# A change to a kernel

A Trainium2 kernel in raw Bass. Each change is traced through the code before it is run; then its result is given, and at the end why.

## The inputs

From the reference program:

~~~python
kernel_name = 'mk_metaformer_d2_conv_nhwc256_r4_c0e1d2'
~~~

The reference program's inputs, by name, type and shape:

~~~text
x: float32 [32, 16, 16, 64]
L0_conv_w1: float32 [3, 3, 64, 64]
L0_conv_b1: float32 [64]
L0_conv_w2: float32 [3, 3, 64, 64]
L0_conv_b2: float32 [64]
L0_ffn_router_w: float32 [8, 64]
L0_ffn_w1: float32 [8, 64, 64]
L0_ffn_b1: float32 [8, 64]
L0_ffn_w2: float32 [8, 64, 64]
L0_ffn_b2: float32 [8, 64]
L1_conv_Wd: float32 [8, 64, 64]
L1_conv_Wc: float32 [64, 512]
L1_conv_bc: float32 [64]
L1_ffn_Wr: float32 [64, 8]
L1_ffn_br: float32 [8]
L1_ffn_W1: float32 [8, 64, 64]
L1_ffn_b1: float32 [8, 64]
L1_ffn_g1: float32 [8, 64]
L1_ffn_be1: float32 [8, 64]
L1_ffn_m1: float32 [8, 64]
L1_ffn_v1: float32 [8, 64]
L1_ffn_W2: float32 [8, 64, 64]
L1_ffn_b2: float32 [8, 64]
L1_ffn_g2: float32 [8, 64]
L1_ffn_be2: float32 [8, 64]
L1_ffn_m2: float32 [8, 64]
L1_ffn_v2: float32 [8, 64]
L1_ffn_Wo: float32 [8, 64, 64]
L1_ffn_bo: float32 [8, 64]
~~~

## The kernel

This version passes the check below. Parts that the changes do not touch are left out, as marked.

~~~python
from contextlib import ExitStack
import concourse.bass as bass
from concourse import mybir
ALU = mybir.AluOpType
ACT = mybir.ActivationFunctionType
AX = mybir.AxisListType
F32 = mybir.dt.float32
F32R = mybir.dt.float32r
P = 128
B, H, W, C = 32, 16, 16, 64
E = 8
T = 4
NP = B // 2
KP = E // 2
CH = P * T
NB = NP // 2
T2 = 2 * T
NG = 4
GP = NP // NG
M = H * W
PADH, PADW = H + 2, W + 2
EPS_C, EPS_T, EPS_BN = 1e-6, 1e-5, 1e-3
ROUNDS = 3
DIRECTIONS = [(0, -1), (1, -1), (1, 0), (1, 1), (0, 1), (-1, 1), (-1, 0), (-1, -1)]
VECS = ["L1_ffn_b1", "L1_ffn_g1", "L1_ffn_be1", "L1_ffn_m1", "L1_ffn_v1",
        "L1_ffn_b2", "L1_ffn_g2", "L1_ffn_be2", "L1_ffn_m2", "L1_ffn_v2"]
ROW = {name: KP * n for n, name in enumerate(VECS)}
ROW_GB1 = KP * len(VECS)
ROW_GB2 = ROW_GB1 + 1
ROW_BC = ROW_GB1 + 2
ROW_ROUTER = ROW_GB1 + 4
ROW_B1 = ROW_ROUTER + E
NROWS = ROW_B1 + E
def wait(eng, sem, value):
    if isinstance(value, int) and value <= 0:
        return
    eng.wait_ge(sem, value)
def rep(ap, axis, n):
    shape = list(ap.shape)
    shape[axis] = n
    return ap.broadcast_to(shape)
def metaformer_kernel(nc, a, out):
    ctx = ExitStack()
    with ctx:
        def sb(name, shape, dt=F32):
            return ctx.enter_context(nc.sbuf_tensor(name, shape, dt))
        sems = {}
        def sem(name):
            sems[name] = ctx.enter_context(nc.semaphore(name))
            return sems[name]
        pair = [ctx.enter_context(nc.psum_tensor(f"pair{i}", [P, 2, 512], F32)) for i in range(4)]
        bank = [pair[i // 2][:, i % 2, :] for i in range(8)]
# ... lines 53 to 58 left out
        spread = [xs_ffn[:, :, :].rearrange("p e n -> p (e n)").rearrange("p (e i n) -> p e i n", e=E, i=2),
                  hid[:, :, :, :, :].rearrange("p a b c n -> p (a b c n)").rearrange("p (e i n) -> p e i n", e=E, i=2)]
        ident = sb("ident", [P, P])
        two_ident15 = sb("two_ident15", [P, C])
        same_img = sb("same_img", [P, P])
# ... lines 64 to 111 left out
        YZ = sb("YZ", [P, NP, 2, C])
# ... lines 113 to 131 left out
        both = sb("both", [P, T2 * E])
        cw = sb("cw", [P, T2 * E])
        cT = sb("cT", [T2 * E, 2, P])
        c_dram = nc.dram_tensor("c_dram", [NB, 2, E, CH], F32)
        xp = sb("xp", [P, 2, PADH, 2, PADW])
# ... lines 137 to 156 left out
        S = sem
# ... lines 158 to 218 left out
        tok_T = S("tok_T")
        tok_T_copied = S("tok_T_copied")
        logits_done = S("logits_done")
        route_step = S("route_step")
        route_tanh = S("route_tanh")
        c_T = S("c_T")
        bias_in = S("bias_in")
        c_copied = S("c_copied")
        c_written = S("c_written")
        c_spread = [S(f"c_spread{k}") for k in range(KP)]
# ... lines 229 to 271 left out
        def blk(t, b):
            return t[:, bass.ds(2 * b, 2), :].rearrange("p i (t c) -> p (i t) c", c=C)
        STEPS = 2 * ROUNDS
        def ns_group(n):
            return 2 * (n // STEPS) + n % 2
        def ns_last(n):
            return n % STEPS >= STEPS - 2
        def z_moves(n):
            return sum(not ns_last(m) for m in range(n))
        GRAM_BANK, Y0_BANK = (0, 1, 6, 6), (2, 3, 6, 6)
        HP = NP // 2
        COL_ZU, COL_W, COL_C1, COL_C2 = 0, 2 * NP, 4 * NP, 6 * NP
        COL_VECS = 8 * NP
        def halves(j):
            return slice(C * j, C * (j + 1))
        def on_diag(t, gr, j):
            return t[halves(j), GP * gr:GP * (gr + 1), halves(j)]
        block = ctx.enter_context(nc.Block())
        @block.sync
        def _(sp):
# ... lines 292 to 329 left out
            for b in range(NB):
                sp.wait_ge(c_copied, b + 1)
                sp.dma_start(c_dram.ap()[b].rearrange("h e (r n) -> (h e r) n", r=T), cT[:, b % 2, :]).then_inc(c_written, 16)
                sp.wait_ge(c_written, 16 * (b + 1))
                for k in range(KP):
# ... lines 335 to 344 left out
        W_GATE, W_VEC, W_MOE, W_CONV, W_FFN = 32, 16 * (len(VECS) + 10), 16 * 12, 48, 16 * 12
        def pair_of(product, n):
            if product == "layer1":
                at = 2 * n - 1 + max(0, (n - 3) // 4) if n else 0
            elif product == "layer2":
                at = 2 * n + 2 + max(0, (n - 2) // 4)
            else:
                at = 9 * n + 13
            return pair[(3, 1, 0)[at % 3]]
        @block.gpsimd
        def _(pool):
# ... lines 356 to 361 left out
            g.memset(b2m[:, :, :], 0.0).then_inc(zeroed, 1)
            g.memset(ident[:, :], 0.0).then_inc(consts, 1)
            g.memset(two_ident15[:, :], 0.0).then_inc(consts, 1)
            g.memset(two_ident[:, :], 0.0).then_inc(consts, 1)
# ... lines 366 to 375 left out
            def fill(tile, value, base, pattern):
                return g.affine_select(out=tile, in_=tile, compare_op=ALU.not_equal, fill=value, base=base,
                                       pattern=pattern, channel_multiplier=1)
            fill(ident[:, :], 1.0, 0, [[-1, P]]).then_inc(consts, 1)
            n = 21
            for tile, value, step in ((two_ident, 1.0, (0, -C)), (two_ident15, 1.5, (0, -C)), (half_mean, 1.0 / B, (0, -C, C))):
# ... lines 382 to 390 left out
            def tok_rstd(gr):
                pool.wait_ge(tok_mean_var, gr + 1)
                wait(pool, tok_rstd_ready, gr)
                g.tensor_scalar(veps[:, :], mv2[:, gr % 2, :, 1], EPS_C, None, ALU.add).then_inc(tok_var_eps, 1)
                pool.wait_ge(tok_var_eps, gr + 1)
                wait(pool, tok_normed, gr)
                g.tensor_tensor(rstd[:, :], veps[:, :], neg_half[:, :], ALU.pow).then_inc(tok_rstd_ready, 1)
            def centre_rows(gr):
                pool.wait_ge(row_mean, gr + 1)
                wait(pool, rows_T, 2 * (gr - 1))
                wait(pool, row_squares, GP * (gr - 1))
                g.tensor_tensor(xcc[gr % 2][:, :, :], xn[:, GP * gr:GP * (gr + 1), :],
                                rep(rmean[:, gr % 2, :].rearrange("p (n o) -> p n o", o=1), 2, M), ALU.subtract).then_inc(rows_centred, 1)
# ... lines 404 to 437 left out
            def moe_x1(b):
                if b >= NB:
                    return
                pool.wait_ge(gate_ready, 1 if b < NB // 2 else 2)
                gx = blk(xn, b).rearrange("p (i t) c -> p i t c", t=T)
                gb = rep(gate[:, 2 * b:2 * b + 2, :].rearrange("p i (o c) -> p i o c", o=1), 2, T)
                g.tensor_tensor(gx, gx, gb, ALU.mult).then_inc(gated, 1)
                pool.wait_ge(gated, b)
                g.tensor_tensor(blk(x, b), blk(x, b), blk(xn, b), ALU.add).then_inc(x1_ready, 1)
            def moe_rstd(b):
                if b >= NB:
                    return
                pool.wait_ge(moe_mean_var, b + 1)
                wait(pool, moe_rstd_ready, b)
                g.tensor_scalar(veps[:, 0:T2], mv[:, 0:T2, 1], EPS_T, None, ALU.add).then_inc(moe_var_eps, 1)
                pool.wait_ge(moe_var_eps, b + 1)
                wait(pool, moe_normed, b)
                g.tensor_tensor(rstd[:, 0:T2], veps[:, 0:T2], neg_half[:, 0:T2], ALU.pow).then_inc(moe_rstd_ready, 1)
            def moe_sub(b):
                if b >= NB:
                    return
                pool.wait_ge(moe_normed, b)
                g.tensor_tensor(xc[:, :, :], blk(x, b), rep(mv[:, 0:T2, 0].rearrange("p (n o) -> p n o", o=1), 2, C),
                                ALU.subtract).then_inc(moe_centred, 1)
            def moe_mult(b):
                if b >= NB:
                    return
                pool.wait_ge(moe_centred, b + 1)
                pool.wait_ge(moe_rstd_ready, b + 1)
                pool.wait_ge(tok_T, b - 1)
                pool.wait_ge(moe_residual, b - 1)
                g.tensor_tensor(xnb[:, b % 2].rearrange("p (t i) c -> p t i c", i=2), xc[:, :, :].rearrange("p (i t) c -> p t i c", i=2),
                                rep(rstd[:, 0:T2].rearrange("p (i t o) -> p t i o", i=2, o=1), 3, C), ALU.mult).then_inc(moe_normed, 1)
            def moe_resid(b):
                if b >= NB:
                    return
                pool.wait_ge(moe_normed, b + 1)
                xb = blk(x, b).rearrange("p (i t) c -> p t i c", i=2)
                g.tensor_tensor(xb, xb, xnb[:, b % 2].rearrange("p (t i) c -> p t i c", i=2), ALU.add).then_inc(moe_residual, 1)
# ... lines 477 to 497 left out
            def ln_scale(st, b):
                pool.wait_ge(ln_var_ready[st], b + 1)
                wait(pool, ln_normed[st], b - 1)
                g.tensor_tensor(ln_rstd[:, st, b % 2, :], ln_var[:, st, b % 2, :], neg_half[:, 0:T2], ALU.pow).then_inc(ln_rstd_ready[st], 1)
# ... lines 502 to 527 left out
        def _(dve):
            v = nc.vector
            def over(col, n, c=C):
                return rep(col.rearrange("p (n o) -> p n o", o=1), 2, c)
# ... lines 532 to 548 left out
            def tok_sub(gr):
                xg = x[:, GP * gr:GP * (gr + 1), :].rearrange("p i (t c) -> p (i t) c", c=C)
                ng = xn[:, GP * gr:GP * (gr + 1), :].rearrange("p i (t c) -> p (i t) c", c=C)
                dve.wait_ge(tok_mean_var, gr + 1)
                v.tensor_tensor(ng, xg, over(mv2[:, gr % 2, :, 0], 16), ALU.subtract).then_inc(tok_centred, 1)
# ... lines 554 to 578 left out
            def diagonals(n):
                gr = ns_group(n)
                dve.wait_ge(ns_YZ_copied, n + 1)
                for j in range(2):
                    last = v.tensor_copy(on_diag(Zd, gr, j), YZ[halves(j), GP * gr:GP * (gr + 1), 1, :])
                last.then_inc(ns_Z_on_diag, 1)
            def row_sums(gr):
                gs = slice(GP * gr, GP * (gr + 1))
                dve.wait_ge(ns_YZ_copied, STEPS * (gr // 2) + STEPS - 1 + gr % 2)
                v.tensor_reduce(u_sum[:, gs], YZ[:, gs, 0, :], AX.X, ALU.add).then_inc(u_summed, 1)
                dve.wait_ge(u_summed, gr + 1)
                own = rep(same_img[:, 0:P:C].rearrange("p (o n) -> p o n", o=1), 1, GP)
                v.tensor_tensor(u_own[:, gs, :], over(u_sum[:, gs], GP, 2), own, ALU.mult).then_inc(u_split, 1)
            def moe_stat(b, t):
                if b >= NB:
                    return
                if t == 0:
                    wait(dve, x1_ready, b)
                    wait(dve, moe_mean_var, b)
                v.bn_stats(stats[:, t, :], blk(x, b)[:, t, :]).then_inc(moe_slot_stats, 1)
            def moe_aggr(b):
                dve.wait_ge(moe_slot_stats, T2 * (b + 1))
                wait(dve, moe_var_eps, b)
                wait(dve, moe_centred, b)
                for t in range(T2):
                    last = v.bn_aggr(mv[:, t, :], stats[:, t, :])
                last.then_inc(moe_mean_var, 1)
            def moe_stats(b):
                for t in range(T2):
                    moe_stat(b, t)
                moe_aggr(b)
            def moe_sub(b):
                dve.wait_ge(moe_mean_var, b + 1)
                wait(dve, moe_normed, b)
                v.tensor_tensor(xc[:, :, :], blk(x, b), over(mv[:, 0:T2, 0], T2), ALU.subtract).then_inc(moe_centred, 1)
            def moe_mult(b):
                u = b % 2
                dve.wait_ge(moe_rstd_ready, b + 1)
                dve.wait_ge(moe_centred, b + 1)
                wait(dve, moe_residual, b - 1)
                wait(dve, tok_T, b - 1)
                v.tensor_tensor(xnb[:, u].rearrange("p (t i) c -> p t i c", i=2), xc[:, :, :].rearrange("p (i t) c -> p t i c", i=2),
                                rep(rstd[:, 0:T2].rearrange("p (i t o) -> p t i o", i=2, o=1), 3, C), ALU.mult).then_inc(moe_normed, 1)
            ROUTE = 16
            def route(b, part, ahead=NB):
# ... lines 624 to 628 left out
                TT = v.tensor_tensor
                def step(n, after):
                    dve.wait_ge(route_step, base + after)
                if part == 0:
                    dve.wait_ge(logits_done, b + 1)
                    v.tensor_reduce(mx(0), by_e(lg), AX.X, ALU.max).then_inc(route_step, 1)
                    moe_stat(ahead, 0)
                    step(2, 1)
                    TT(by_e(raw1), by_e(lg), bc(mx(0)), ALU.is_equal).then_inc(route_step, 1)
                    moe_stat(ahead, 1)
                    step(3, 2)
                    TT(raw1, raw1, rank[:, :], ALU.mult).then_inc(route_step, 1)
                    moe_stat(ahead, 2)
                    step(4, 3)
                    v.tensor_reduce(mx(2), by_e(raw1), AX.X, ALU.max).then_inc(route_step, 1)
                    moe_stat(ahead, 3)
                    step(5, 4)
                    TT(by_e(one1[:, :]), by_e(raw1), bc(mx(2)), ALU.is_equal).then_inc(route_step, 1)
                    moe_stat(ahead, 4)
                    step(6, 5)
                    v.scalar_tensor_tensor(out=tmp, in0=one1[:, :], scalar=-3.0e38, in1=lg, op0=ALU.mult, op1=ALU.add).then_inc(route_step, 1)
                    moe_stat(ahead, 5)
                    step(7, 6)
                    v.tensor_reduce(mx(1), by_e(tmp), AX.X, ALU.max).then_inc(route_step, 1)
                    step(8, 7)
                    wait(dve, route_tanh, b)
                    TT(mx(4), mx(1), mx(0), ALU.subtract).then_inc(route_step, 1)
                    TT(by_e(one2), by_e(tmp), bc(mx(1)), ALU.is_equal).then_inc(route_step, 1)
                if part == 1:
                    step(10, 9)
                    TT(one2, one2, rank[:, :], ALU.mult).then_inc(route_step, 1)
                    moe_stat(ahead, 6)
                    step(11, 10)
                    v.tensor_reduce(mx(3), by_e(one2), AX.X, ALU.max).then_inc(route_step, 1)
                    moe_stat(ahead, 7)
                    step(12, 11)
                    TT(by_e(one2), by_e(one2), bc(mx(3)), ALU.is_equal).then_inc(route_step, 1)
                    step(13, 12)
                    TT(diff, one2, one1[:, :], ALU.subtract).then_inc(route_step, 1)
                    TT(both[:, :], one1[:, :], one2, ALU.add).then_inc(route_step, 1)
                if part == 2:
                    dve.wait_ge(route_tanh, b + 1)
                    step(15, 14)
                    TT(by_e(diff), by_e(diff), bc(mx(5)), ALU.mult).then_inc(route_step, 1)
                    step(16, 15)
                    wait(dve, c_T, b)
                    TT(cw[:, :], diff, both[:, :], ALU.add).then_inc(route_step, 1)
            def moe_add(b):
                dve.wait_ge(moe_y_back, b + 1)
                dve.wait_ge(moe_residual, b + 1)
                xb = x[:, 2 * b:2 * b + 2, :].rearrange("p i n -> p (i n)")
                v.tensor_tensor(xb, xb, bank[7 if b == NB - 1 else 6], ALU.add).then_inc(moe_added, 1)
            def moe_scale(b, k):
                N = KP * b + k
                dve.wait_ge(c_spread[k], 32 * (b + 1))
                dve.wait_ge(hidden_gelu, 2 * N + 2)
                wait(dve, second_done, N - 1)
                v.tensor_tensor(scaled[:, N % 2].rearrange("p u i n -> p i u n"),
                                pair[N % 2][:, :, :].rearrange("p i (u n) -> p i u n", u=2),
                                spread[b % 2][:, 2 * k:2 * k + 2, :, :].rearrange("p u i n -> p i u n"), ALU.mult).then_inc(hidden_scaled, 1)
# ... lines 689 to 699 left out
            def ln_vars(st, b):
                dve.wait_ge(ln_squared[st], b + 1)
                dve.wait_ge(ln_eps, st + 1)
                wait(dve, ln_rstd_ready[st], b - 1)
                v.tensor_reduce(ln_var[:, st, b % 2, :], ln_sq[st], AX.X, ALU.add).then_inc(ln_var_ready[st], 1)
            def ln_mult(st, b):
                dve.wait_ge(ln_rstd_ready[st], b + 1)
                wait(dve, ffn_T if st else mix_T, b - 1)
                xc_ = ln_c[:, st, b % 2].rearrange("p (i t) c -> p t i c", i=2)
                rs_ = rep(ln_rstd[:, st, b % 2, :].rearrange("p (i t o) -> p t i o", i=2, o=1), 3, C)
                v.tensor_tensor(ln_x[:, st, b % 2].rearrange("p (t i) c -> p t i c", i=2), xc_, rs_,
                                ALU.mult).then_inc(ln_last_normed if st else ln_normed[0], 1)
            def mix_add(b):
                dve.wait_ge(mix_back_done, b + 1)
                xb = x[:, 2 * b:2 * b + 2, :].rearrange("p i n -> p (i n)")
                v.tensor_tensor(xb, xb, bank[7], ALU.add).then_inc(mix_added, 1)
            def ns_t(n):
                gr = ns_group(n)
                dve.wait_ge(ns_ZY, n + 1)
                for j in range(2):
                    p = bank[gr % 2][halves(j), 0:GP * C].rearrange("p (i c) -> p i c", c=C)
                    i15 = rep(two_ident15[halves(j), :].rearrange("p (o n) -> p o n", o=1), 1, GP)
                    last = v.scalar_tensor_tensor(out=on_diag(Td, gr, j), in0=p, scalar=-0.5, in1=i15, op0=ALU.mult, op1=ALU.add)
                last.then_inc(ns_T_ready, 1)
            def y_terms(h):
                hs = slice(HP * h, HP * (h + 1))
                dve.wait_ge(u_summed, 2 * h + 2)
                for j in range(2):
                    v.tensor_scalar(yv[:, 1, hs, j], u_sum[halves(j), hs], 1.5 / C, None, ALU.mult).then_inc(y_terms_ready, 1)
                dve.wait_ge(root_trace, 1)
                for j in range(2):
                    v.tensor_copy(yv[:, 0, hs, j], root[halves(j), hs]).then_inc(y_terms_ready, 1)
            def z_columns(h):
                hs = slice(HP * h, HP * (h + 1))
                dve.wait_ge(zu_done, h + 1)
                for j in range(2):
                    c0 = COL_ZU + 2 * HP * h + j
                    v.tensor_copy(z_own[halves(j), hs, j], bank[4][0:C, c0:c0 + 2 * HP - 1:2]).then_inc(zu_split, 1)
# ... lines 738 to 746 left out
            def gate_rows(h):
                hs = slice(HP * h, HP * (h + 1))
                dve.wait_ge(conv2_tanh, h + 1)
                for j in range(2):
                    v.tensor_scalar(gsig[halves(j), hs], g2[:, hs, j], 0.5, 0.5, ALU.mult, ALU.add).then_inc(gate_rows_ready, 1)
                dve.wait_ge(gate_rows_ready, 3 * h + 2)
                v.tensor_tensor(gspread[:, hs, :], over(gsig[:, hs], HP), rep(two_ident[:, :].rearrange("p (o c) -> p o c", o=1), 1, HP),
                                ALU.mult).then_inc(gate_rows_ready, 1)
# ... lines 755 to 888 left out
            def rstep(n, ins):
                ins.then_inc(rt_vector, 1)
# ... lines 891 to 913 left out
            def spread_in(k):
                dve.wait_ge(rt_spread, k + 1)
                v.tensor_copy(wspread[:, k].rearrange("p u t n -> p (u t n)"), bank[4][:, :]).then_inc(rt_copied_vector, 1)
# ... lines 917 to 922 left out
                else:
                    dve.wait_ge(rt_copied_vector, k // 2 + 1)
                for u in range(2):
                    h = pair_of("layer2", n)[:, u, :].rearrange("p (j n) -> p j n", j=2)
                    w = rep(wspread[:, k, u].rearrange("p (o t) n -> p o (t n)", o=1), 1, 2)
                    v.scalar_tensor_tensor(out=hid2[:, n % 2, u, :].rearrange("p (j n) -> p j n", j=2), in0=h,
                                           scalar=neg_shift2[:, k, u:u + 1], in1=w, op0=ALU.max, op1=ALU.mult).then_inc(layer2_scaled, 1)
            def ffn_add(b):
                dve.wait_ge(ffn_y_back, b + 1)
                dve.wait_ge(const_added, b + 1)
                xb = x[:, 2 * b:2 * b + 2, :].rearrange("p i n -> p (i n)")
                v.tensor_tensor(xb, xb, pair_of("back", b)[:, 0, :], ALU.add).then_inc(ffn_added, 1)
            spread_in(0)
            dve.wait_ge(neg_shift_dup, 4)
            ffn_scale(0)
            spread_in(2)
            dve.wait_ge(rt_tensor, 5)
            rstep(R_CTAB, v.tensor_copy(ctab[:, :], bank[4][:, 0:T * C]))
            for n in range(1, KP * NB):
                ffn_scale(n)
                if n > KP and n % KP == 1:
                    ffn_add(n // KP - 1)
            ffn_add(NB - 1)
        @block.scalar
        def _(act_e):
            s = nc.scalar
            def z_diagonals(gr):
                act_e.wait_ge(Z0_ready, gr + 1)
                act_e.wait_ge(diag_zero, 1)
                for j in range(2):
                    last = s.activation(on_diag(Zd, gr, j), YZ[halves(j), GP * gr:GP * (gr + 1), 1, :], ACT.Copy)
                last.then_inc(Z0_on_diag, 1)
            def first_y(gr):
                act_e.wait_ge(Y0_done, gr + 1)
                s.activation(YZ[:, GP * gr:GP * (gr + 1), 0, :], bank[Y0_BANK[gr]][:, 0:GP * C].rearrange("p (i c) -> p i c", c=C),
                             ACT.Copy).then_inc(Y0_copied, 1)
            def squares_and_rows(gr):
                act_e.wait_ge(rows_centred, gr + 1)
                for i in range(GP):
                    if gr or i:
                        act_e.wait_ge(row_squares, GP * gr + i)
                    s.activation(sqj[:, :], xcc[gr % 2][:, i, :], ACT.Square,
                                 accum_out=sumsq[:, GP * gr + i:GP * gr + i + 1]).then_inc(row_squares, 1)
                for c in range(2):
                    act_e.wait_ge(rows_T, 2 * gr + c + 1)
                    wait(act_e, gram_done, gr)
                    s.activation(xT[:, c, :], bank[4 + c][:, :], ACT.Copy).then_inc(rows_T_copied, 1)
            def ns_copy(n):
                gr = ns_group(n)
                act_e.wait_ge(ns_TYTZ, n + 1)
                s.activation(YZ[:, GP * gr:GP * (gr + 1), :, :].rearrange("p i s c -> p (i s c)"), bank[2 + gr % 2][:, :],
                             ACT.Copy).then_inc(ns_YZ_copied, 1)
            def gate_relu(h):
                cs_ = slice(2 * HP * h, 2 * HP * (h + 1))
                act_e.wait_ge(conv1_done, h + 1)
                s.activation(g1[:, cs_], bank[4][0:C, COL_C1 + 2 * HP * h:COL_C1 + 2 * HP * (h + 1)], ACT.Relu,
                             bias=cols[0:C, ROW_GB1:ROW_GB1 + 1]).then_inc(conv1_relu, 1)
            def gate_tanh(h):
                cs_ = slice(2 * HP * h, 2 * HP * (h + 1))
                act_e.wait_ge(conv2_done, h + 1)
                act_e.wait_ge(cols_ready, 2)
                s.activation(g2[:, :, :].rearrange("p i j -> p (i j)")[:, cs_], bank[4][0:C, COL_C2 + 2 * HP * h:COL_C2 + 2 * HP * (h + 1)],
                             ACT.Tanh, scale=0.5, bias=half_gb2[:, 0:1]).then_inc(conv2_tanh, 1)
            def gate_out(h):
                act_e.wait_ge(gate_in_psum, h + 1)
                s.activation(gate[:, HP * h:HP * (h + 1), :].rearrange("p i c -> p (i c)"), bank[5][:, :], ACT.Copy).then_inc(gate_ready, 1)
            squares_and_rows(0)
            squares_and_rows(1)
            z_diagonals(0)
            first_y(0)
            squares_and_rows(2)
            z_diagonals(1)
            first_y(1)
            z_diagonals(2)
            first_y(2)
            ns_copy(0)
            ns_copy(1)
            squares_and_rows(3)
            ns_copy(2)
            ns_copy(3)
            z_diagonals(3)
            first_y(3)
            ns_copy(4)
            ns_copy(5)
            act_e.wait_ge(cols_ready, 1)
            act_e.wait_ge(consts_v, 2)
            for i in range(2):
                s.activation(router[halves(i), i, :], cols[halves(i), ROW_ROUTER:ROW_B1], ACT.Copy).then_inc(router_ready, 1)
            act_e.wait_ge(consts, 30)
            s.activation(sel[:, :, :], sel_f[:, :, :], ACT.Copy).then_inc(w_hi, 1)
            ns_copy(6)
            act_e.wait_ge(conv_wT, 1)
            s.activation(wdT[:, :, 0, :], bank[6][0:C, :].rearrange("p (d c) -> p d c", d=8), ACT.Copy).then_inc(conv_wTs, 1)
            ns_copy(7)
            gate_relu(0)
            s.activation(wdT[:, :, 1, :], bank[6][0:C, :].rearrange("p (d c) -> p d c", d=8), ACT.Copy).then_inc(conv_wTs, 1)
            gate_tanh(0)
            ns_copy(8)
            s.activation(wcT[:, :, :].rearrange("p d c -> p (d c)"), bank[7][0:C, :], ACT.Copy).then_inc(conv_wTs, 1)
            ns_copy(9)
            gate_out(0)
            ns_copy(10)
            ns_copy(11)
            def evac_x(b):
                act_e.wait_ge(tok_T, b + 1)
                wait(act_e, hidden_done, KP * (b - 2))
                s.activation(xs[:, b % 3, :], bank[6], ACT.Copy).then_inc(tok_T_copied, 1)
            def tanh(b):
                act_e.wait_ge(route_step, 16 * b + 8)
                wait(act_e, route_step, 16 * (b - 1) + 15)
                s.activation(m12[:, 5, :], m12[:, 4, :], ACT.Tanh, scale=0.5).then_inc(route_tanh, 1)
            def c_copy(b):
                act_e.wait_ge(c_T, b + 1)
                wait(act_e, c_written, 16 * (b - 1))
                wait(act_e, second_done, KP * (b - 2) + 1)
                s.activation(cT[:, b % 2, :], bank[7][0:T2 * E, P:2 * P], ACT.Copy, scale=0.5).then_inc(c_copied, 1)
            def evac_y(b):
                act_e.wait_ge(second_done, KP * (b + 1))
                wait(act_e, moe_y_back, b)
                s.activation(yTs[:, :].rearrange("p (h n) -> p h n", h=2), pair[2][:, :, 0:2 * P], ACT.Copy).then_inc(moe_y_copied, 1)
            def gelu(b, k):
                N = KP * b + k
                act_e.wait_ge(hidden_done, N + 1)
                for u in range(2):
                    h = pair[N % 2][:, :, 2 * P * u:2 * P * (u + 1)]
                    e = ROW_B1 + 2 * k + u
                    s.activation(h, h, ACT.Gelu, bias=cols[:, e:e + 1]).then_inc(hidden_gelu, 1)
            def ln_square(st, b):
                act_e.wait_ge(ln_centred[st], b + 1)
                wait(act_e, ln_var_ready[st], b)
                s.activation(ln_sq[st][:, :, 0:C], ln_c[:, st, b % 2], ACT.Square, scale=0.125).then_inc(ln_squared[st], 1)
            def mix_pad(b):
                act_e.wait_ge(mix_T, b + 1)
                wait(act_e, conv_done, b - 1)
                src = bank[6][:, :].rearrange("p (t i r w) -> p i r w t", t=T, i=2, r=H)
                for j in range(2):
                    dst = xp[:, b % 2, 1:H + 1, j, 1:W + 1].rearrange("p r (w t) -> p r w t", t=T)
                    last = s.activation(dst, src[:, j], ACT.Copy)
                last.then_inc(mix_padded, 1)
            def mix_bias(b):
                act_e.wait_ge(conv_done, b + 1)
                wait(act_e, mix_back_done, b - 1)
                for i in range(2):
                    src = pair[2 * (b % 2)][:, i, 0:2 * P].rearrange("p (r j q u) -> p u j r q", r=H, j=2, u=2)
                    for u in range(2):
                        last = s.activation(cvs[:, b % 2, i, u, :].rearrange("p (j r q) -> p j r q", j=2, r=H), src[:, u], ACT.Identity,
                                            bias=cols[:, ROW_BC:ROW_BC + 1])
                last.then_inc(conv_copied, 1)
            def ffn_in(b):
                act_e.wait_ge(ffn_T, b + 1)
                s.activation(xs_ffn[:, b, :], bank[2 + b % 2][:, :], ACT.Copy).then_inc(ffn_T_copied, 1)
            act_e.wait_ge(conv_v, 1)
            s.activation(vconv[:, :, :], bank[7][:, :].rearrange("p (d o) -> p d o", d=8), ACT.Copy).then_inc(conv_vs, 1)
            gate_relu(1)
            gate_tanh(1)
            evac_x(0)
            evac_x(1)
            gate_out(1)
            tanh(0)
            c_copy(0)
            for b in range(NB):
                gelu(b, 0)
                if b == 0:
                    tanh(1)
                if b + 2 < NB:
                    evac_x(b + 2)
                if b == NB - 1:
                    ln_square(0, 0)
                gelu(b, 1)
                if b:
                    evac_y(b - 1)
                if b + 1 < NB:
                    c_copy(b + 1)
                gelu(b, 2)
                if b == NB - 1:
                    ln_square(0, 1)
                gelu(b, 3)
                if b + 2 < NB:
                    tanh(b + 2)
            act_e.wait_ge(consts_v, 1)
            mix_pad(0)
            evac_y(NB - 1)
            ln_square(0, 2)
            for b in range(NB + 3):
                if b + 1 < NB:
                    mix_pad(b + 1)
                if b + 3 < NB:
                    ln_square(0, b + 3)
                if b < NB:
                    mix_bias(b)
                if 1 <= b < NB + 1:
                    ln_square(1, b - 1)
                if b == NB - 1:
                    s.activation(fm[:, 3, :], neg_half[:, 0:T], ACT.Exp).then_inc(rt_exp_table, 1)
                if b >= 3:
                    ffn_in(b - 3)
            def first_relu(n):
                k = n % KP
                act_e.wait_ge(layer1_done, n + 1)
                wait(act_e, layer2_done, n - 1)
                s.activation(hid1[:, n % 2, :, :], pair_of("layer1", n)[:, :, :], ACT.Relu, scale=bn1[:, 0, k:k + 1],
                             bias=bn1[:, 1, k:k + 1]).then_inc(layer1_relu, 1)
            def evac_f(b):
                act_e.wait_ge(layer3_done, KP * (b + 1))
                wait(act_e, ffn_y_back, b)
                s.activation(yTf[:, :, :], pair[2][:, :, 0:2 * P], ACT.Copy).then_inc(ffn_y_copied, 1)
            act_e.wait_ge(bn_step, 11)
            first_relu(0)
            act_e.wait_ge(rt_vector, R_SUB)
            s.activation(fl[:, 2], fl[:, 1], ACT.Exp).then_inc(rt_scalar, 1)
            first_relu(1)
            act_e.wait_ge(rt_tensor, 4)
            s.activation(wT[:, :], bank[1][0:2 * E, :], ACT.Copy).then_inc(rt_scalar, 1)
            for i in range(2):
                act_e.wait_ge(rt_spread, 2 * i + 2)
                s.activation(wspread[:, 2 * i + 1].rearrange("p u t n -> p (u t n)"), bank[5][:, :], ACT.Copy).then_inc(rt_copied_scalar, 1)
            for n in range(2, KP * NB):
                first_relu(n)
                if n > KP and n % KP == 1:
                    evac_f(n // KP - 1)
            evac_f(NB - 1)
        @block.tensor
        def _(pe):
            t = nc.tensor
            def rows_out(gr):
                pe.wait_ge(rows_centred, gr + 1)
                wait(pe, rows_T_copied, 2 * gr)
                for c in range(2):
                    for i in range(GP):
                        last = t.transpose(bank[4 + c][:, P * i:P * (i + 1)], xcc[gr % 2][:, i, P * c:P * (c + 1)], ident[:, :])
                    last.then_inc(rows_T, 1)
                pe.wait_ge(row_squares, GP * (gr + 1))
# ... lines 1155 to 1157 left out
            def gram(gr):
                pe.wait_ge(rows_T_copied, 2 * gr + 2)
                if gr == 3:
                    pe.wait_ge(Y0_copied, gr)
                for i in range(GP):
                    cs_ = slice(P * i, P * (i + 1))
                    for c in range(2):
                        last = t.matmul(bank[GRAM_BANK[gr]][:, cs_], xT[:, c, cs_], xT[:, c, cs_], start=(c == 0), stop=(c == 1))
                last.then_inc(gram_done, 1)
            def first_product(gr):
                pe.wait_ge(Z0_on_diag, gr + 1)
                for i in range(GP):
                    k = GP * gr + i
                    last = t.matmul(bank[Y0_BANK[gr]][:, C * i:C * (i + 1)], Zd[:, k, :], Ac[:, k, :], start=True, stop=True)
                last.then_inc(Y0_done, 1)
            def prod_p(n):
                gr = ns_group(n)
                pe.wait_ge(Y0_copied, gr + 1)
                if n % STEPS >= 2:
                    pe.wait_ge(ns_YZ_copied, n - 1)
                    pe.wait_ge(ns_Z_on_diag, z_moves(n - 1))
                wait(pe, ns_T_ready, n - 1)
                for i in range(GP):
                    k = GP * gr + i
                    last = t.matmul(bank[gr % 2][:, C * i:C * (i + 1)], Zd[:, k, :], YZ[:, k, 0, :], start=True, stop=True)
                last.then_inc(ns_ZY, 1)
            def prod_yz(n):
                gr = ns_group(n)
                pe.wait_ge(ns_T_ready, n + 1)
                wait(pe, ns_YZ_copied, n - 1)
                for i in range(GP):
                    k = GP * gr + i
                    last = t.matmul(bank[2 + gr % 2][:, P * i:P * (i + 1)], Td[:, k, :],
                                    YZ[:, k, :, :].rearrange("p s c -> p (s c)"), start=True, stop=True)
                last.then_inc(ns_TYTZ, 1)
            def z_times_u(h):
                for i in range(HP * h, HP * (h + 1)):
                    pe.wait_ge(u_split, i // GP + 1)
                    last = t.matmul(bank[4][0:C, COL_ZU + 2 * i:COL_ZU + 2 * i + 2], YZ[:, i, 1, :], u_own[:, i, :], start=True, stop=True)
                last.then_inc(zu_done, 1)
            def y_times_zu(h):
                pe.wait_ge(zu_split, 2 * h + 2)
                for i in range(HP * h, HP * (h + 1)):
                    last = t.matmul(bank[4][0:C, COL_W + 2 * i:COL_W + 2 * i + 2], YZ[:, i, 0, :], z_own[:, i, :], start=True, stop=True)
                last.then_inc(yzu_done, 1)
            def gate_conv1(h):
                pe.wait_ge(y_ready, 2 * h + 2)
                pe.wait_ge(w_gate, W_GATE)
                t.matmul(bank[4][0:C, COL_C1 + 2 * HP * h:COL_C1 + 2 * HP * (h + 1)], gw1[:, :],
                         yv[:, 3, HP * h:HP * (h + 1), :].rearrange("p i j -> p (i j)"), start=True, stop=True).then_inc(conv1_done, 1)
            def gate_conv2(h):
                cs_ = slice(2 * HP * h, 2 * HP * (h + 1))
                pe.wait_ge(conv1_relu, h + 1)
                t.matmul(bank[4][0:C, COL_C2 + 2 * HP * h:COL_C2 + 2 * HP * (h + 1)], gw2[:, :], g1[:, cs_],
                         start=True, stop=True).then_inc(conv2_done, 1)
            def gate_spread(h):
                pe.wait_ge(gate_rows_ready, 3 * h + 3)
                wait(pe, gate_ready, h)
                t.matmul(bank[5][:, :], same_img[:, :], gspread[:, HP * h:HP * (h + 1), :].rearrange("p i c -> p (i c)"),
                         start=True, stop=True).then_inc(gate_in_psum, 1)
            pe.wait_ge(consts, 30)
            rows_out(0)
            gram(0)
            rows_out(1)
            gram(1)
            first_product(0)
            rows_out(2)
            prod_p(0)
            gram(2)
            first_product(1)
            prod_p(1)
            first_product(2)
            prod_yz(0)
            prod_yz(1)
            rows_out(3)
            prod_p(2)
            prod_p(3)
            gram(3)
            prod_yz(2)
            prod_yz(3)
            pe.wait_ge(w_vec, W_VEC)
            pe.wait_ge(rows_T_copied, 2 * NG)
            t.transpose(bank[4][:, COL_VECS:COL_VECS + NROWS], vec_rows[:, :], ident[0:NROWS, 0:NROWS]).then_inc(vecs_ready, 1)
            prod_p(4)
            prod_p(5)
            first_product(3)
            prod_yz(4)
            prod_yz(5)
            prod_p(6)
            prod_p(7)
            prod_yz(6)
            pe.wait_ge(cols_ready, 1)
            z_times_u(0)
            pe.wait_ge(w_conv, W_CONV)
            pe.wait_ge(trace_all, 1)
            for k in range(4):
                t.transpose(bank[6][0:C, P * k:P * (k + 1)], wd[:, k, :], ident[:, :])
            for d in range(8):
                last = t.transpose(bank[7][0:C, C * d:C * (d + 1)], wc[:, d, :], ident[0:C, 0:C])
            last.then_inc(conv_wT, 1)
            prod_yz(7)
            y_times_zu(0)
            prod_p(8)
            gate_conv1(0)
            prod_p(9)
            gate_conv2(0)
            prod_yz(8)
            prod_yz(9)
            gate_spread(0)
            prod_p(10)
            prod_p(11)
            prod_yz(10)
            prod_yz(11)
            pe.wait_ge(bn_step, 10)
            pe.wait_ge(conv_wTs, 3)
            for k in range(KP):
                last = t.transpose(bank[6][:, P * k:P * (k + 1)], rep(bn2[:, 0, k:k + 1], 1, P), ident[:, :])
            last.then_inc(s2_spread, 1)
            for d in range(8):
                last = t.matmul(bank[7][:, C * d:C * (d + 1)],
                                wdT[:, d, :, :].rearrange("p o c -> p (o c)"),
                                wcT[:, d, :], start=True, stop=True)
            last.then_inc(conv_v, 1)
            z_times_u(1)
            y_times_zu(1)
            def moe_x(b):
                pe.wait_ge(moe_normed, b + 1)
                wait(pe, tok_T_copied, b)
                wait(pe, moe_added, b - 3)
                for j in range(T):
                    last = t.transpose(bank[6][:, P * j:P * (j + 1)], xnb[:, b % 2, 2 * j:2 * j + 2, :].rearrange("p i c -> p (i c)"), ident[:, :])
                last.then_inc(tok_T, 1)
            def moe_logits(b):
                pe.wait_ge(tok_T_copied, b + 1)
                wait(pe, c_copied, b)
                o = bank[7][:, 0:T2 * E].rearrange("p (h e i u) -> p h u i e", h=2, e=E, i=2)
                for j in range(T):
                    last = t.matmul(o[:, j // 2, j % 2], xs[:, b % 3, P * j:P * (j + 1)], router[:, :, :], start=True, stop=True)
                last.then_inc(logits_done, 1)
            def moe_c(b):
                pe.wait_ge(route_step, 16 * (b + 1))
                t.transpose(bank[7][0:T2 * E, P:2 * P], cw[:, :], ident[:, :]).then_inc(c_T, 1)
            def moe_first(b, k):
                N = KP * b + k
                wait(pe, hidden_scaled, N - 1)
                if k == 0:
                    pe.wait_ge(tok_T_copied, b + 1)
                for u in range(2):
                    e = 2 * k + u
                    for i in range(2):
                        for th in range(2):
                            last = t.matmul(pair[N % 2][halves(th), i, 2 * P * u:2 * P * (u + 1)], w1f[halves(i), C * e:C * (e + 1)],
                                            xs[halves(i), b % 3, 2 * P * th:2 * P * (th + 1)], start=True, stop=True)
                last.then_inc(hidden_done, 1)
            def moe_bias(b):
                wait(pe, moe_y_copied, b)
                pe.wait_ge(c_copied, b + 1)
                for th in (1, 0):
                    for u in range(2):
                        for i in range(2):
                            last = t.matmul(pair[2][halves(i), th, P * u:P * (u + 1)], b2m[:, 4 * th + 2 * i + u, :], cT[:, b % 2, :],
                                            start=(u == 0), stop=False)
                    if th:
                        last.then_inc(bias_in, 1)
            def moe_second(b, k):
                N = KP * b + k
                if k == 0:
                    moe_bias(b)
                pe.wait_ge(hidden_scaled, N + 1)
                for u in range(2):
                    for th in range(2):
                        if k == 0 and u == 0 and th:
                            pe.wait_ge(bias_in, b + 1)
                        for i in range(2):
                            last = t.matmul(pair[2][halves(i), th, 0:2 * P], w2[halves(th), 2 * k + u, :], scaled[halves(th), N % 2, u, i, :],
                                            start=False, stop=(k == KP - 1 and u == 1))
                last.then_inc(second_done, 1)
            def moe_back(b):
                pe.wait_ge(moe_y_copied, b + 1)
                wait(pe, tok_T_copied, min(b + 3, NB))
                if b == NB - 1:
                    pe.wait_ge(c_copied, NB)
                o = bank[7 if b == NB - 1 else 6].rearrange("p (i t c) -> p t i c", i=2, t=T)
                for j in range(T):
                    last = t.transpose(o[:, j], yTs[:, P * j:P * (j + 1)], ident[:, :])
                last.then_inc(moe_y_back, 1)
            def mix_x(b):
                pe.wait_ge(ln_normed[0], b + 1)
                wait(pe, mix_padded, b)
                if b == 0:
                    pe.wait_ge(moe_added, NB - 1)
                for j in range(T):
                    last = t.transpose(bank[6][:, P * j:P * (j + 1)], ln_x[:, 0, b % 2, 2 * j:2 * j + 2, :].rearrange("p i c -> p (i c)"), ident[:, :])
                last.then_inc(mix_T, 1)
            def ffn_x(b):
                if b < NB - 1:
                    pe.wait_ge(ln_normed[1], b + 1)
                else:
                    pe.wait_ge(ln_last_normed, 1)
                wait(pe, ffn_T_copied, b - 1)
                o = bank[2 + b % 2].rearrange("p (j t n) -> p t j n", j=2, t=T)
                for j in range(T):
                    last = t.transpose(o[:, j], ln_x[:, 1, b % 2, 2 * j:2 * j + 2, :].rearrange("p i c -> p (i c)"), ident[:, :])
                last.then_inc(ffn_T, 1)
            def mix_conv(b):
                pe.wait_ge(mix_padded, b + 1)
                wait(pe, conv_copied, b - 1)
                if b == 1:
                    pe.wait_ge(moe_added, NB)
                rows = [xp[halves(i), b % 2].rearrange("p r j w -> p (r j) w") for i in range(2)]
                for d, (dx, dy) in enumerate(DIRECTIONS):
                    for i in range(2):
                        src = rows[i][:, 2 * (1 - dy):2 * (1 - dy + H), 1 - dx:1 - dx + W].rearrange("p a (q h u) -> p h a q u", h=2, u=2)
                        for half in range(2):
                            last = t.matmul(pair[2 * (b % 2)][halves(half), i, 0:2 * P], vconv[halves(i), d, :], src[:, half],
                                            start=(d == 0), stop=(d == 7))
                last.then_inc(conv_done, 1)
            def mix_back(b):
                pe.wait_ge(conv_copied, b + 1)
                wait(pe, mix_added, b)
                o = bank[7].rearrange("p (i h u c) -> p i u h c", i=2, h=2, u=2)
                for i in range(2):
                    for u in range(2):
                        last = t.transpose(o[:, i, u], cvs[:, b % 2, i, u, :], ident[:, :])
                last.then_inc(mix_back_done, 1)
            gate_conv1(1)
            pe.wait_ge(f2_scaled, 2)
            moe_x(0)
            gate_conv2(1)
            pe.wait_ge(conv_vs, 1)
            pe.wait_ge(router_ready, 2)
            moe_logits(0)
            moe_x(1)
            gate_spread(1)
            pe.wait_ge(w_moe, W_MOE)
            pe.wait_ge(ns_YZ_copied, 2 * STEPS)
            moe_first(0, 0)
            moe_first(0, 1)
            pe.wait_ge(gate_ready, 2)
            pe.wait_ge(conv2_tanh, 2)
            moe_c(0)
            moe_logits(1)
            for b in range(NB):
                if b:
                    moe_first(b, 0)
                    moe_second(b - 1, 2)
                if b + 2 < NB:
                    moe_x(b + 2)
                if b:
                    moe_first(b, 1)
                    moe_second(b - 1, 3)
                if b + 1 < NB:
                    moe_c(b + 1)
                moe_first(b, 2)
                moe_second(b, 0)
                if b:
                    moe_back(b - 1)
                if b + 2 < NB:
                    moe_logits(b + 2)
                moe_first(b, 3)
                moe_second(b, 1)
            mix_x(0)
            moe_second(NB - 1, 2)
            moe_second(NB - 1, 3)
            moe_back(NB - 1)
            pe.wait_ge(hidden_gelu, 8 * NB)
            pe.wait_ge(hidden_scaled, KP * NB)
            for b in range(NB + 1):
                if b + 1 < NB:
                    mix_x(b + 1)
                if b < NB:
                    mix_conv(b)
                if b >= 1:
                    mix_back(b - 1)
                if b >= 3:
                    ffn_x(b - 3)
            pe.wait_ge(b2_sel, 4)
            for k in range(KP):
                last = t.matmul(bank[4][0:2 * E, 0:C], b2sel[:, k, :, :].rearrange("p s e -> p (s e)"), fo[:, k, :],
                                start=(k == 0), stop=(k == KP - 1))
            last.then_inc(rt_tensor, 1)
            def ffn1(n):
                b, k = n // KP, n % KP
                if k == 0:
                    pe.wait_ge(ffn_T_copied, b + 1)
                if n > KP and k == 0:
                    pe.wait_ge(ffn_added, b - 1)
                elif n > KP and k == 3:
                    pe.wait_ge(layer1_relu, n)
                else:
                    wait(pe, layer2_scaled, 2 * (n - 2))
                for r in range(2):
                    for u in range(2):
                        e = 2 * k + u
                        last = t.matmul(pair_of("layer1", n)[halves(u), r, :], f1f[halves(r), C * e:C * (e + 1)], xs_ffn[halves(r), b, :],
                                        start=True, stop=True)
                last.then_inc(layer1_done, 1)
            def ffn2(n):
                k = n % KP
                pe.wait_ge(layer1_relu, n + 1)
                if n > KP and k == 2:
                    pe.wait_ge(layer2_scaled, 2 * n)
                for u in range(2):
                    for r in range(2):
                        last = t.matmul(pair_of("layer2", n)[halves(r), u, :], f2[halves(u), k, :], hid1[halves(u), n % 2, r, :],
                                        start=True, stop=True)
                last.then_inc(layer2_done, 1)
            def ffn3(n):
                b, k = n // KP, n % KP
                if k == 0:
                    wait(pe, ffn_y_copied, b)
                pe.wait_ge(layer2_scaled, 2 * n + 2)
                for u in range(2):
                    for r in range(2):
                        for half in range(2):
                            last = t.matmul(pair[2][halves(half), r, 0:2 * P], fo2[halves(r), 2 * k + u, :],
                                            hid2[halves(r), n % 2, u, :].rearrange("p (j h u n) -> p h u j n", j=2, h=2, u=2)[:, half],
                                            start=(k == 0 and u == 0), stop=(k == KP - 1 and u == 1))
                last.then_inc(layer3_done, 1)
            def ffn_back(b):
                pe.wait_ge(ffn_y_copied, b + 1)
                pe.wait_ge(layer2_scaled, 2 * min(KP * b + KP + 1, KP * NB))
                o = pair_of("back", b)[:, 0, :].rearrange("p (r h j c) -> p r j h c", r=2, h=2, j=2)
                for r in range(2):
                    for j in range(2):
                        last = t.transpose(o[:, r, j], yTf[:, r, P * j:P * (j + 1)], ident[:, :])
                last.then_inc(ffn_y_back, 1)
            pe.wait_ge(batch_sum, NB - 2)
            for q in range(2):
                t.matmul(bank[0][:, 0:T * C], half_mean[:, :], fsum[:, q:T2:2, :],
                         start=(q == 0), stop=False)
            for b in (NB - 2, NB - 1):
                if b == NB - 1:
                    pe.wait_ge(ln_last_normed, 1)
                else:
                    pe.wait_ge(ln_normed[1], b + 1)
                for q in range(2):
                    last = t.matmul(bank[0][:, 0:T * C], half_mean[:, :], ln_x[:, 1, b % 2, q:T2:2, :],
                                    start=False, stop=(b == NB - 1 and q == 1))
            last.then_inc(rt_tensor, 1)
            ffn_x(NB - 2)
            pe.wait_ge(rt_vector, R_FEAT)
            for j in range(T):
                last = t.transpose(bank[1][0:C, P * j:P * (j + 1)], feat[:, j, :], ident[:, :])
            last.then_inc(rt_tensor, 1)
            ffn_x(NB - 1)
            ffn1(0)
            pe.wait_ge(rt_vector, R_FEATT)
            for j in range(T):
                last = t.matmul(bank[0][:, E * j:E * (j + 1)], featT[:, P * j:P * (j + 1)], wr[:, :], start=True, stop=True)
            last.then_inc(rt_logits, 1)
            pe.wait_ge(ffn_T_copied, NB)
            ffn1(1)
            pe.wait_ge(rt_vector, R_WL)
            for j in range(T):
                last = t.transpose(bank[1][0:2 * E, P * j:P * (j + 1)], whl[:, j, :, :].rearrange("p s e -> p (s e)").bitcast(F32), ident[:, :])
            last.then_inc(rt_tensor, 1)
            def weights_out(k):
                for u in range(2):
                    one = rep(sel[0:2 * E, k, C * u:C * u + 1], 1, P)
                    last = t.matmul(bank[4 + k % 2][:, 2 * P * u:2 * P * (u + 1)], one, wT[:, :].rearrange("p (t n) -> p t n", t=T)[:, :, 0:C],
                                    start=True, stop=True)
                last.then_inc(rt_spread, 1)
            pe.wait_ge(rt_scalar, 2)
            weights_out(0)
            weights_out(1)
            pe.wait_ge(f2_scaled, 2)
            ffn2(0)
            pe.wait_ge(rt_copied_vector, 1)
            weights_out(2)
            pe.wait_ge(rt_copied_scalar, 1)
            weights_out(3)
            pe.wait_ge(rt_copied_vector, 2)
            for j in range(T):
# ... lines 1532 to 1545 left out
_INS = ['x', 'L0_conv_w1', 'L0_conv_b1', 'L0_conv_w2', 'L0_conv_b2', 'L0_ffn_router_w', 'L0_ffn_w1', 'L0_ffn_b1',
# ... lines 1547 to 1549 left out
_OUTS = [((32, 16, 16, 64), 'float32')]
def kernel(**inputs):
# ... lines 1552 to 1557 left out
    for name in _INS:
        arr = _np.ascontiguousarray(inputs[name])
        arrays[f"in_{name}_dram"] = arr
        args[name] = nc.dram_tensor(f"in_{name}_dram", arr.shape, _mybir.dt.from_np(arr.dtype), kind="ExternalInput").ap()
    outs = []
    for i, (shape, dtype) in enumerate(_OUTS):
        dt = _mybir.dt.from_np(_np.dtype(dtype))
        outs.append(nc.dram_tensor(f"out_{i}_dram", shape, dt, kind="ExternalOutput").ap())
# ... lines 1566 to 1570 left out
~~~

## The check

Each version is built for the chip and then run in the instruction-level simulator with its race detector on. The run must end, and the outputs must be finite and agree with the reference within bounds. A version can fail by a data race, a semaphore race, a deadlock, NaN or inf, wrong values, a read of memory that it has not written, or a refusal by the build. The simulator fills memory that was never written with NaN and refuses most reads of bytes that still belong to an earlier tile.

## Change 1, to the kernel above

~~~diff
--- before.py
+++ after.py
@@ -1035,7 +1035,7 @@
                 act_e.wait_ge(c_T, b + 1)
                 wait(act_e, c_written, 16 * (b - 1))
                 wait(act_e, second_done, KP * (b - 2) + 1)
-                s.activation(cT[:, b % 2, :], bank[7][0:T2 * E, P:2 * P], ACT.Copy, scale=0.5).then_inc(c_copied, 1)
+                s.activation(cT[:, b % 2, :], bank[6][0:T2 * E, 0:P], ACT.Copy, scale=0.5).then_inc(c_copied, 1)
             def evac_y(b):
                 act_e.wait_ge(second_done, KP * (b + 1))
                 wait(act_e, moe_y_back, b)
@@ -1284,19 +1284,21 @@
                 pe.wait_ge(moe_normed, b + 1)
                 wait(pe, tok_T_copied, b)
                 wait(pe, moe_added, b - 3)
+                wait(pe, c_copied, b - 1)
                 for j in range(T):
                     last = t.transpose(bank[6][:, P * j:P * (j + 1)], xnb[:, b % 2, 2 * j:2 * j + 2, :].rearrange("p i c -> p (i c)"), ident[:, :])
                 last.then_inc(tok_T, 1)
             def moe_logits(b):
                 pe.wait_ge(tok_T_copied, b + 1)
-                wait(pe, c_copied, b)
+                wait(pe, route_step, 16 * b)
                 o = bank[7][:, 0:T2 * E].rearrange("p (h e i u) -> p h u i e", h=2, e=E, i=2)
                 for j in range(T):
                     last = t.matmul(o[:, j // 2, j % 2], xs[:, b % 3, P * j:P * (j + 1)], router[:, :, :], start=True, stop=True)
                 last.then_inc(logits_done, 1)
             def moe_c(b):
                 pe.wait_ge(route_step, 16 * (b + 1))
-                t.transpose(bank[7][0:T2 * E, P:2 * P], cw[:, :], ident[:, :]).then_inc(c_T, 1)
+                pe.wait_ge(tok_T_copied, min(b + 2, NB))
+                t.transpose(bank[6][0:T2 * E, 0:P], cw[:, :], ident[:, :]).then_inc(c_T, 1)
             def moe_first(b, k):
                 N = KP * b + k
                 wait(pe, hidden_scaled, N - 1)
@@ -1334,9 +1336,7 @@
                 last.then_inc(second_done, 1)
             def moe_back(b):
                 pe.wait_ge(moe_y_copied, b + 1)
-                wait(pe, tok_T_copied, min(b + 3, NB))
-                if b == NB - 1:
-                    pe.wait_ge(c_copied, NB)
+                pe.wait_ge(c_copied, min(b + 3, NB))
                 o = bank[7 if b == NB - 1 else 6].rearrange("p (i t c) -> p t i c", i=2, t=T)
                 for j in range(T):
                     last = t.transpose(o[:, j], yTs[:, P * j:P * (j + 1)], ident[:, :])
@@ -1408,12 +1408,12 @@
                     moe_second(b - 1, 3)
                 if b + 1 < NB:
                     moe_c(b + 1)
+                if b + 2 < NB:
+                    moe_logits(b + 2)
                 moe_first(b, 2)
                 moe_second(b, 0)
                 if b:
                     moe_back(b - 1)
-                if b + 2 < NB:
-                    moe_logits(b + 2)
                 moe_first(b, 3)
                 moe_second(b, 1)
             mix_x(0)
~~~

### Trace

1. The diff in order.
 - `c_copy` now reads `bank[6][0:T2 * E, 0:P]`, not bank 7 columns 128:256.
 - `moe_x` gains a wait for `c_copied` at b-1.
 - `moe_logits` waits for `route_step` 16b in place of `c_copied` b.
 - `moe_c` gains `tok_T_copied` min(b+2, 8) and writes bank 6 columns 0:128.
 - `moe_back` waits for `c_copied` min(b+3, 8) and loses its `tok_T_copied` wait and its last-trip `c_copied` wait.
 - `moe_logits(b + 2)` moves ahead of `moe_first(b, 2)`.

2. Operands. T2*E is 64, so the transpose of `cw` [128, 64] gives [64, 128], the same shape at partition 0 in both banks. The Trainium skill's PSUM page lets ScalarE read PSUM and TensorE write it. The only writer of the new bytes before `c_copy` is `moe_c`, through `c_T`.

3. Prologue. PE issues `moe_x(0)`, `moe_logits(0)`, `moe_x(1)`, ..., `moe_c(0)`, `moe_logits(1)`. `moe_c(0)` needs `tok_T_copied` 2, that is `evac_x(1)`; ScalarE issues it before `gate_out(1)` and `tanh(0)`, and `moe_x(1)` is already queued. `moe_logits(1)` needs `route_step` 16, which `moe_c(0)` has already required. Nothing circular here.

4. Can `moe_c` overwrite tokens? In trip b it is `moe_c(b+1)`, after `moe_x(b+2)`; the wait is min(b+3, 8), so `evac_x(b+2)` has finished. At b=0 it is 3; at b=3 it is 6; at b=6 it is 8, all eight copied. Conversely `moe_x(2)` waits for `c_copied` 1, hence `c_copy(0)`, and `moe_x(7)` in trip 5 waits for 6, hence `c_copy(5)`, the transpose of trip 4. Both directions are held.

5. `moe_back(b-1)` in trip b overwrites bank 6 after `moe_c(b+1)`. Its wait is min(b+2, 8): trip 1 gives 3, `c_copy(2)`; trip 6 gives 8, `c_copy(7)`; trip 7 gives 8. The dropped `tok_T_copied` wait is implied, because `moe_c(b+1)` already needed b+3. `moe_back(7)` into bank 7 follows `moe_c(7)`, which needed `route_step` 128, so the last logits have been read.

6. Bank 7 logits. Could `moe_logits(b+2)` meet a reader of the former logits? `route_step` 16(b+2) counts all sixteen VectorE steps of route b+1, and those that take `lg` lie in part 0. ScalarE no longer reads routing weights there. The definition of `lg` is left out, but its part 0 uses are printed.

7. Deadlock. Trip b on ScalarE: `gelu(b,0)`, `evac_x(b+2)`, `gelu(b,1)`, `evac_y(b-1)`, `c_copy(b+1)`, `gelu(b,2)`. `moe_back(b-1)` waits for that `c_copy`, which needs `c_T` b+2, `second_done` 4(b-1)+1 and an older `c_written`; their PE producers precede `moe_back`. `moe_c(b+1)` waits for `evac_x(b+2)`, which needs `hidden_done` 4b and `tok_T` b+3, also already issued. `moe_x(b+2)` needs `c_copy(b)`, from the ScalarE trip before. The moved logits wait for nothing beyond what `moe_c(b+1)` and the tokens need. No cycle shows.

8. Can `moe_c` hit a bank 6 result that `moe_add` is still reading? In trips 0 to 5, `moe_x(b+2)` waits for `moe_added` b-1, covering `moe_back(b-2)`. Trip 6 has no `moe_x(8)`: `moe_c(7)` follows `moe_back(4)`, read by `moe_add(4)`. One wait that remains is `route_step` 128 from VectorE, a strict FIFO queue by the TensorE page. If `moe_add(4)` precedes `route(7, 2)` there, it is ordered; the calling order is left out (lines 755 to 888).

9. Printed hints on that order: `tanh(7)` comes after `gelu(5, 3)` on ScalarE, and part 2 waits for it, while `moe_y_back` 5 is raised before `moe_first(5, 3)`. Thus the addition is ready well before route 7 ends. In the passing code `moe_back(5)` already overwrote this bank without a `moe_added` wait, leaning on VectorE order up to `moe_scale(6, 0)` or `route(7, 2)`. That fits an early addition without proving it.

10. The tail: `mix_x(0)` waits for `moe_added` 7, after `moe_back(6)`, which followed `c_copy(7)`; bank 6 is free.

11. Forecast: a pass. The riskiest access is `moe_c(7)` into bank 6 against `moe_add(4)`, closed by `pe.wait_ge(route_step, 16 * (b + 1))` if the unseen VectorE order is as the hints suggest; otherwise a bank 6 data race would be met first.

Verdict before the run: it passes the check (chance of passing: 77 in 100).

### Result

The version passed the check. It also gave the right result on a Trainium2 chip.

## Why change 1 passed

A near version failed with a data race:

~~~text
PsumBankConflict: PSUM bank conflict (core 0): PE WRITE(pair3) and the earlier Activation READ(pair3) both use PSUM bank 6, partitions 0-31, and nothing orders them: the earlier instruction is Activation instruction #65 and engine PE is only synchronized with Activation instructions through #64.
Prior Instruction I-2112 : ACT Activation wait:S[c_T]>=1 out=[dt.float32@cT_set:[[256, 64], [1, 128]]] in=[dt.float32@pair3_set:[[1024, 64], [1, 128]], 0, 0.5, 0] func=ActivationFunctionType.Copy  update:S[c_copied]++1
[cut]
~~~

From that version to this one:

~~~diff
--- before.py
+++ after.py
@@ -1285,4 +1285,5 @@
                 wait(pe, tok_T_copied, b)
                 wait(pe, moe_added, b - 3)
+                wait(pe, c_copied, b - 1)
                 for j in range(T):
                     last = t.transpose(bank[6][:, P * j:P * (j + 1)], xnb[:, b % 2, 2 * j:2 * j + 2, :].rearrange("p i c -> p (i c)"), ident[:, :])
~~~

The weak place is the next token transpose into bank 6. `c_copy` now reads `bank[6][0:T2 * E, 0:P]`, and `moe_x` then writes that whole bank. The line that keeps it right is `wait(pe, c_copied, b - 1)`.

The near version lacks exactly that line. Its prior instruction waits for `c_T` >= 1 and updates `c_copied`, so it is `c_copy(0)`. The PE write is not named; it is likely `moe_x(2)` in trip 0. That call otherwise waits only for `moe_normed` 3 and `tok_T_copied` 2, and ScalarE issues `evac_x(1)` before `c_copy(0)`. Instruction #64 is likely `tanh(0)`, which `route_step` 16 already implies. With the line, `moe_x(2)` needs `c_copied` 1.

By the printed waits, `moe_x(3)` is covered even without it: `moe_second(0, 2)` before it waits for `hidden_scaled` 3, which needs `hidden_gelu` 6, and ScalarE issues `gelu(0, 2)` after `c_copy(1)`. From `moe_x(4)` on, the earlier `moe_back` already covers it: `moe_back(0)` waits for `c_copied` 3.

The rule is in the message and in the Trainium skill's PSUM page: a TensorE write and a ScalarE read must not meet in one bank and quadrant. Before the change, `c_copy` read bank 7, and `moe_logits` waited with `wait(pe, c_copied, b)`.

The trace in hindsight. The forecast was right. Step 4 decided it: `moe_x(2)` waits for `c_copied` 1, which is the ordering the near version lacked.

Step 2 is false: "The only writer of the new bytes before `c_copy` is `moe_c`". `moe_x(0)` and `moe_x(1)` also write bank 6 columns 0:128 before `c_copy(0)`; step 3 itself lists those calls.

Steps 8 and 9 rested on the left-out VectorE calling order. The pass shows no conflict between `moe_c(7)` and `moe_add(4)` in the simulator, but it does not print what orders them. Step 11 ranked that pair above the one the near run exposed.

To carry over. When a result moves into a PSUM bank that another TensorE writer reuses, check that the next such writer waits for the new reader on ScalarE, above all in the first trips, before later waits cover it.
